# A change to a kernel

A Trainium2 kernel in Tile for eight cores. Each change is traced through the code before it is run; then its result is given, and at the end why.

## The inputs

From the reference program:

~~~python
kernel_name = 'mk_xattn_seq_d2_seqx_r4_65af5c'
~~~

The reference program's inputs, by name, type and shape, before any split over the cores:

~~~text
x: bfloat16 [4, 1024, 256]
ctx_1024: bfloat16 [4, 154, 256]
L0_xattn_Wq1: bfloat16 [256, 256]
L0_xattn_Wkv1: bfloat16 [256, 512]
L0_xattn_Wo1: bfloat16 [256, 256]
L0_xattn_bo1: bfloat16 [256]
L0_xattn_Wq2: bfloat16 [256, 256]
L0_xattn_Wkv2: bfloat16 [256, 512]
L0_xattn_Wo2: bfloat16 [256, 256]
L0_xattn_bo2: bfloat16 [256]
L0_xattn_Wff1: bfloat16 [256, 2048]
L0_xattn_bff1: bfloat16 [2048]
L0_xattn_Wff2: bfloat16 [1024, 256]
L0_xattn_bff2: bfloat16 [256]
L0_xattn_ln1_s: bfloat16 [256]
L0_xattn_ln1_b: bfloat16 [256]
L0_xattn_ln2_s: bfloat16 [256]
L0_xattn_ln2_b: bfloat16 [256]
L0_xattn_ln3_s: bfloat16 [256]
L0_xattn_ln3_b: bfloat16 [256]
L1_xattn_Wq: bfloat16 [256, 256]
L1_xattn_bq: bfloat16 [256]
L1_xattn_Wk: bfloat16 [256, 256]
L1_xattn_bk: bfloat16 [256]
L1_xattn_Wv: bfloat16 [256, 256]
L1_xattn_bv: bfloat16 [256]
~~~

## The kernel

This version passes the check below. Parts that the changes do not touch are left out, as marked.

~~~python
from collections import deque
from concourse import mybir, bass
F32 = mybir.dt.float32
BF = mybir.dt.bfloat16
I32 = mybir.dt.int32
U32 = mybir.dt.uint32
AF = mybir.ActivationFunctionType
ALU = mybir.AluOpType
AX = mybir.AxisListType
ET = mybir.EngineType
EPS = 1e-5
NK = 154
LIMIT = 60.0
def input_shard_spec():
    return {
        "x": (("core_a", "core_b"), None, None),
# ... lines 17 to 93 stand in the diff
    half = pid % 2
    W = lambda n: ins["L0_xattn_" + n]
    L = lambda n: ins["L1_xattn_" + n]
    flow = Flow()
    lead = []
    with (
        tc.sbuf_pool(name="const", bufs=1) as cp,
        tc.sbuf_pool(name="work", bufs=1) as wk,
        tc.sbuf_pool(name="pbuf", bufs=7) as pp,
        tc.psum_pool(name="spool", bufs=2) as sp,
        tc.psum_pool(name="upool", bufs=2) as up,
        tc.psum_pool(name="mpool", bufs=2) as mp,
    ):
        mm = nc.tensor.matmul
        tp = nc.tensor.transpose
        wide = [False]
        turn = [0]
        def ps(dt=F32):
            n = 512 if dt == F32 else 1024
            if wide[0]:
                turn[0] += 1
                if turn[0] % 2:
# ... lines 116 to 192 left out
        def rstd_pow(var, n, tag):
            rs = wk.tile([128, n], F32, name="rs" + tag, tag="rs" + tag, bufs=2)
            ve = wk.tile([128, n], F32, name="ve" + tag, tag="ve" + tag, bufs=2)
            nc.vector.tensor_scalar(ve[:], var, EPS, None, op0=ALU.add)
# ... lines 197 to 203 left out
        def ln1_transpose(i, act=False):
# ... lines 205 to 208 left out
            for k in range(2):
                if act and k:
                    nc.scalar.activation(zT[i][:, k, :], pt[:, k, :], AF.Identity, scale=s1f[:, k : k + 1], bias=b1f[:, k : k + 1])
                else:
                    nc.vector.tensor_scalar(zT[i][:, k, :], pt[:, k, :], s1[:, k : k + 1], b1[:, k : k + 1], op0=ALU.mult, op1=ALU.add)
# ... lines 214 to 219 left out
        def proj_kq0(g):
# ... lines 221 to 223 left out
            flow.made.add(("k", 0, g // 2, g))
        def proj_k(i, gg):
            pk = proj(None, [(wk1p, 2 * gg, i), (wk1p, 2 * gg + 1, i)])
            nc.vector.tensor_copy(kTt[i - 1][gg][:], pk)
            flow.made.add(("k", i, gg))
        def proj_q1(gg):
# ... lines 230 to 232 left out
            flow.made.add(("q1", gg))
        def proj_v(i):
# ... lines 235 to 239 left out
            flow.made.add(("v", i))
        def attn1_items(n, kp_major, ub, done, shift=None):
            c, qs = n // 2, slice(n % 2 * 128, n % 2 * 128 + 128)
            order = [(g, kp) for kp in range(4) for g in range(4)] if kp_major else [(g, kp) for g in range(4) for kp in range(4)]
            utile, left = {}, {g: 4 for g in range(4)}
            span = 4 if kp_major else 2
            todo = []
            def values():
                for g, kp, pt in todo:
                    flow.need(lead[0], ("v", kp))
                    b, a = divmod(g, span)
                    if b not in utile:
                        utile[b] = up.tile([128, 512], F32, name="u", tag="u")
                    u = utile[b][:, 128 * a : 128 * a + 128]
                    for kk in range(2):
                        for j in range(4):
                            mm(
                                u[32 * j : 32 * j + 32, :],
                                lhsT=va[kp][:, kk, 4 * g + j, :],
                                rhs=pt[:, j // 2, j % 2, kk, :],
                                start=left[g] == 4 and kk == 0 and a == 0,
                                stop=left[g] == 1 and kk == 1,
                                skip_group_check=True,
                            )
                    left[g] -= 1
                for g in dict.fromkeys(g for g, _, _ in todo):
                    if g % span == span - 1 and left[g] == 0:
                        gs = list(range(g + 1 - span, g + 1))
                        nc.vector.tensor_copy(ub[:, gs[0] : g + 1, :], utile[g // span][:, 0 : 128 * span].rearrange("p (a n) -> p a n", a=span))
                        done(gs)
                todo.clear()
            def make(g, kp):
                box = {}
                def scores():
                    flow.need(lead[0], ("k", 0, g // 2, g) if kp == 0 else ("k", kp, g // 2))
                    if c == 1:
                        flow.need(lead[0], ("q1", g // 2))
                    st = sp.tile([128, 2, 2, 2, 128], F32, name="s", tag="s")
                    box["s"] = st
                    for kk in range(2):
                        for j in (0, 2, 1, 3):
                            r = slice(64 * (j // 2), 64 * (j // 2) + 64)
                            o = st[:, j // 2, j % 2, kk, :]
                            mm(o, lhsT=kT(kp, g)[r, kk * 128 : (kk + 1) * 128], rhs=qp[c][r, j % 2, g, qs], start=True, stop=shift is None)
                            if shift is not None:
                                mm(o, lhsT=shift[0][:, 4 * g + j, :], rhs=shift[1][:], start=False, stop=True)
# ... lines 286 to 296 stand in the diff
        k2T = cp.tile([128, 4, 160], BF, name="k2T")
        k2r = cp.tile([128, 16, 32], BF, name="k2r")
        k2a = cp.tile([128, 2, 4, 128], BF, name="k2a")
        v2a = cp.tile([128, 16, 32], BF, name="v2a")
        v2r = cp.tile([128, 4, 128], BF, name="v2r")
        tailmask = cp.tile([128, 32], BF, name="tailmask")
        mrow = cp.tile([128, 4, 32], BF, name="mrow")
        m1T = cp.tile([128, 2, 257], BF, name="m1T")
        aL = cp.tile([128, 2, 160], BF, name="aL")
        c0 = cp.tile([128, 160], BF, name="c0")
        vL = cp.tile([128, 2, 256], BF, name="vL")
        wvLT = cp.tile([128, 2, 256], BF, name="wvLT")
        xb1 = cp.tile([128, 4, 256], F32, name="xb1")
        spread = cp.tile([16, 512], BF, name="spread")
        selh = cp.tile([128, 32], BF, name="selh")
        p3s = [cp.tile([128, 160], BF, name=f"p3{t}") for t in range(2)]
        box = {}
        def idle(n):
# ... lines 315 to 321 stand in the diff
            pad(wk2p, wkv2[:, :, 0:256], g)
            g.memset(qp[1][:].bitcast(U32), 0)
            g.memset(k2r[:].bitcast(U32), 0)
            g.memset(k2a[:].bitcast(U32), 0)
            g.memset(v2a[:, :, 16:32], 1.0)
            g.memset(v2r[:], 0.0)
            g.memset(mrow[:], 0.0)
            g.memset(mrow[0:1, :, 0:26], 1.0)
            g.memset(c0[:], 0.0)
        def pool_late():
            g = nc.gpsimd
            for t in range(4):
                g.tensor_tensor(xb1[:, t, :], x_all[:, t, :], bo1[:], op=ALU.add)
            g.memset(spread[:], 1.0)
            g.affine_select(out=spread[:], in_=spread[:], pattern=[[1, 512]], compare_op=ALU.is_ge, fill=0.0, base=0, channel_multiplier=-32)
            g.affine_select(out=spread[:], in_=spread[:], pattern=[[-1, 512]], compare_op=ALU.is_ge, fill=0.0, base=31, channel_multiplier=32)
            g.memset(wq2p[:, :, :, 16:32], 0.0)
            pad(wq2p, wq2[:], g)
            g.memset(selh[:], 1.0)
            g.affine_select(out=selh[:], in_=selh[:], pattern=[[-32, 32]], compare_op=ALU.is_ge, fill=0.0, base=0, channel_multiplier=1)
            g.affine_select(out=selh[:], in_=selh[:], pattern=[[32, 32]], compare_op=ALU.is_ge, fill=0.0, base=31, channel_multiplier=-1)
            for t in range(2):
                g.memset(p3s[t][:, NK:160], 0.0)
        def late_loads():
            for t, ap in ((wo1, W("Wo1")), (wo2, W("Wo2"))):
                nc.gpsimd.memset(t[:], 0.0)
                v = ap.rearrange("(g j i) n -> j i g n", j=4, i=16)
                for j in range(4):
                    nc.sync.dma_start(out=t[32 * j : 32 * j + 16, :, :], in_=v[j])
                if t is wo1:
                    box["s2"], box["b2"] = colvec("s2", W("ln2_s"), nc.sync), colvec("b2", W("ln2_b"), nc.sync)
            box["s3"], box["b3"] = colvec("s3", W("ln3_s"), nc.sync), colvec("b3", W("ln3_b"), nc.sync)
            box["bo2"] = bcast("bo2", W("bo2"))
            box["bff2"] = bcast("bff2", W("bff2"))
            box["wff1"] = wload("wff1", W("Wff1"), 2, 2048, nc.sync)
            box["wff2"] = wload("wff2", W("Wff2"), 8, 256, nc.sync)
            nc.gpsimd.memset(bff1[:], 0.0)
            nc.sync.dma_start(out=bff1[0:1, :], in_=W("bff1")[1024:2048].rearrange("(o n) -> o n", o=1))
            nc.sync.dma_start(out=bff1c[:], in_=W("bff1")[0:1024].rearrange("(k p) -> p k", p=128))
        def ctx_side():
            pt = ps(BF)[:, 0:320].rearrange("p (k n) -> p k n", k=2)
            for k in range(2):
                tp(pt[:, k, 0:128], ctx[:, 0, k * 128 : (k + 1) * 128], ident[:])
                tp(pt[:, k, 128:160], ctx[0:32, 1, k * 128 : (k + 1) * 128], ident[0:32, 0:32])
# ... lines 366 to 372 stand in the diff
                    g = 2 * gg + a
# ... lines 374 to 380 stand in the diff
                nc.gpsimd.tensor_copy(k2a[r, j % 2, :, :], k2T[r, :, 0:128])
            pv = ps()[:, 0:256]
# ... lines 383 to 389 stand in the diff
            mm(pv[:, 256:288], lhsT=mrow[:], rhs=ones[:, 0:32], start=True, stop=True)
            nc.vector.tensor_copy(tailmask[:], pv[:, 256:288])
            v = pv[:, 0:256].rearrange("p (g h d) -> p g h d", g=4, d=16)
            for j in range(4):
                r = slice(32 * j, 32 * j + 32)
# ... lines 395 to 414 stand in the diff
                    mm(pa[:, 160 * f : 160 * f + 160], lhsT=m1T[:, k, f * 128 : (f + 1) * 128], rhs=cT[:, k, :], start=k == 0, stop=k == 1)
            for k in range(2):
# ... lines 417 to 430 stand in the diff
        def norm_max(dst, srcs, n):
            sqs = []
            for ap in srcs:
                m = ap.shape[1]
# ... lines 435 to 447 stand in the diff
            yield from norm_max(mxq[:, 0:1], [kq0[g][:, 1:2, :] for g in range(4)], 256)
# ... lines 449 to 454 stand in the diff
            nc.vector.tensor_reduce(t[:, 1:2], mxq[:], axis=AX.X, op=ALU.max)
            nc.vector.tensor_reduce(t[:, 2:3], mx2[:, 1:5], axis=AX.X, op=ALU.max)
            nc.vector.tensor_tensor(t[:, 3:4], t[:, 0:1], t[:, 1:2], op=ALU.mult)
            nc.vector.tensor_tensor(t[:, 4:5], mx2[:, 0:1], t[:, 2:3], op=ALU.mult)
            ok = wk.tile([128, 2], BF, name="vok", tag="vok")
            nc.vector.tensor_scalar(ok[:], t[:, 3:5], (8.0 * LIMIT) ** 2, None, op0=ALU.is_le)
            pm = ps()
            mm(pm[0:1, 0:2], lhsT=ones[:, 0:1], rhs=ok[:], start=True, stop=True)
# ... lines 463 to 469 stand in the diff
            G, T = us.shape[1], n // 128
            sm = ps()
            for t in range(T):
                for g in range(G):
                    c = 4 * (t * G + g)
                    mm(sm[:, c : c + 4], lhsT=us[:, g, t * 128 : (t + 1) * 128], rhs=ident[:, 16:128:32], start=True, stop=True)
# ... lines 476 to 509 stand in the diff
                mm(po, lhsT=aT[:, g, :], rhs=wo[:, g, :], start=g == 0, stop=g == 3)
            nc.vector.tensor_tensor(xr[:], po, res, op=ALU.add)
        def post(n, aT, sel=None):
            c, t = n // 2, n % 2
            sfx = str(t)
            x1 = wk.tile([128, 256], F32, name="x1", tag="x1" + sfx)
            out_proj(aT[:], wo1, xb1[:, 2 * c + t, :], x1)
            zzT = wk.tile([128, 2, 128], BF, name="zzT", tag="zzT" + sfx, bufs=2)
            yield from layer_norm_T(x1, box["s2"], box["b2"], zzT, sfx)
            x1b = wk.tile([128, 256], F32, name="x1b", tag="x1b" + sfx)
            nc.gpsimd.tensor_tensor(x1b[:], x1[:], box["bo2"][:], op=ALU.add)
            q2 = wk.tile([128, 4, 128], BF, name="q2", tag="q2" + sfx, bufs=2)
            pq = ps().rearrange("p (g n) -> p g n", g=4)
            for g in range(4):
# ... lines 524 to 534 stand in the diff
                    r = slice(32 * (h % 4), 32 * (h % 4) + 32)
                    sx = ps()[:, 0:NK]
                    mm(sx, lhsT=q2[r, h // 4, :], rhs=k2T[r, h // 4, 0:NK], start=True, stop=True)
                    nc.vector.tensor_reduce(m2[:, h : h + 1], sx, axis=AX.X, op=ALU.max, negate=True)
                pt = ps(BF)[0:16, 0:128]
                tp(pt, m2[:], ident[:])
                mT = wk.tile([16, 128], BF, name="mT2", tag="mT2")
                nc.vector.tensor_copy(mT[:], pt)
            last = mT is None
            pr = wk.tile([128, 4, 128], BF, name="pr", tag="pr" + sfx)
            sr = ps().rearrange("p (g n) -> p g n", g=4)
            for g in range(4):
                mm(sr[:, g, :], lhsT=k2r[:, 4 * g : 4 * g + 4, :], rhs=q2[:, g, :], start=True, stop=last)
# ... lines 548 to 554 stand in the diff
                def scores():
                    s = sp.tile([128, 2, 4, 128], F32, name="s", tag="s")
                    bx["s"] = s
                    for a in range(2):
                        g = 2 * gg + a
                        for j in (0, 2, 1, 3):
                            r = slice(64 * (j // 2), 64 * (j // 2) + 64)
                            mm(s[:, j // 2, 2 * a + j % 2, :], lhsT=k2a[r, j % 2, g, :], rhs=q2[r, g, :], start=True, stop=last)
                            if not last:
                                mm(s[:, j // 2, 2 * a + j % 2, :], lhsT=sel[:, 4 * g + j, :], rhs=mT[:], start=False, stop=True)
                def act():
# ... lines 566 to 572 stand in the diff
            for g in range(4):
                mm(u[:, g, :], lhsT=v2r[:, g, :], rhs=pr[:, g, :], start=g == 0, stop=True, skip_group_check=True)
            for g in range(4):
# ... lines 576 to 582 stand in the diff
            out_proj(aT2[:], wo2, x1b[:], x2)
            zzT = wk.tile([128, 2, 128], BF, name="zzT", tag="zzT" + sfx, bufs=2)
            yield from layer_norm_T(x2, box["s3"], box["b3"], zzT, sfx)
            x2b = wk.tile([128, 256], F32, name="x2b", tag="x2b" + sfx)
            nc.gpsimd.tensor_tensor(x2b[:], x2[:], box["bff2"][:], op=ALU.add)
            hT = wk.tile([128, 8, 128], BF, name="hT", tag="hT" + sfx, bufs=2)
            def make_ff(fp):
                bx = {}
                def scores():
                    pf = sp.tile([128, 2, 4, 128], F32, name="s", tag="s")
                    bx["s"] = pf
                    for w, off in ((0, 1024), (1, 0)):
                        for i in range(2):
                            col = off + (2 * fp + i) * 128
                            if w == 0:
                                mm(pf[:, w, i, :], lhsT=bff1[:, col - 1024 : col - 896], rhs=ones[:, 0:128], start=True, stop=False)
                            for k in range(2):
                                mm(pf[:, w, i, :], lhsT=box["wff1"][:, k, col : col + 128], rhs=zzT[:, k, :], start=w == 1 and k == 0, stop=k == 1)
                def act():
                    th = wk.tile([128, 2, 128], BF, name="th", tag="th" + sfx, bufs=2)
                    nc.scalar.activation(th[:], bx["s"][:, 0, 0:2, :], AF.Tanh, scale=0.851)
                    bx["th"] = th
                def after():
                    a = wk.tile([128, 2, 128], BF, name="ga", tag="ga" + sfx, bufs=2)
                    nc.vector.scalar_tensor_tensor(a[:], bx["th"][:], 1.0, bx["s"][:, 0, 0:2, :], op0=ALU.add, op1=ALU.mult)
# ... lines 608 to 617 stand in the diff
            for f in range(8):
# ... lines 619 to 631 stand in the diff
            for k in range(2):
                mm(s, lhsT=x3T[:, k * 128 : (k + 1) * 128], rhs=aL[:, k, 0:NK], start=False, stop=k == 1)
            nm = wk.tile([128, 1], F32, name="nm", tag="nm" + sfx)
            nc.vector.tensor_reduce(nm[:], s, axis=AX.X, op=ALU.max, negate=True)
            p3 = p3s[t]
            sm = wk.tile([128, 1], F32, name="sm", tag="sm" + sfx)
# ... lines 638 to 656 stand in the diff
        b1f = cp.tile([128, 2], F32, name="b1f")
        def finish_groups(n):
            count = [0]
# ... lines 660 to 671 stand in the diff
            def stats(i):
# ... lines 673 to 721 stand in the diff
            nc.vector.memset(mhalf[:], -0.5)
            nc.gpsimd.memset(wq1p[:, :, :, 16:32], 0.0)
            nc.gpsimd.affine_select(out=ident[:], in_=ones[:, 0:128], pattern=[[-1, 128]], compare_op=ALU.is_equal, fill=0.0, base=0, channel_multiplier=1)
            nc.vector.memset(wk1p[:, :, :, 16:32], 0.0)
            nc.gpsimd.memset(qp[0][:].bitcast(U32), 0)
            nc.vector.memset(va[0][:, :, :, 16:32], 1.0)
            pad(wq1p, wq1[:], nc.gpsimd)
            nc.gpsimd.tensor_copy(s1f[:], s1[:])
            nc.gpsimd.tensor_copy(b1f[:], b1[:])
            for i in range(1, 4):
                nc.gpsimd.memset(va[i][:, :, :, 16:32], 1.0)
            wide[0] = True
            warm = ps()
            for _ in range(26):
                mm(warm[:, 0:256], lhsT=ones[:, 0:128], rhs=ones[:], start=True, stop=True)
            ln1_stats(0)
            sd = wk.tile([128, 2], F32, name="sd", tag="sd")
            nc.scalar.activation(sd[:], mv1[:, 0:2, 1], AF.Sqrt, bias=epsc[:])
            dummy = wk.tile([128, 1], F32, name="dummy", tag="dummy")
            nc.scalar.activation(dummy[:], epsc[:], AF.Exp)
            rs0 = wk.tile([128, 2], F32, name="rsq", tag="rsq")
            pad(wk1p, wkv1[:, :, 0:256], nc.vector)
            nc.vector.reciprocal(rs0[:], sd[:])
            ln1_apply(0, nc.vector, rs0)
            ln1_transpose(0, act=True)
            idle(4)
            pk = proj(None, [(wk1p, 0, 0), (wq1p, 0, 0)])
            idle(10)
            nc.vector.tensor_copy(kq0[0][:, 0, :], pk[:, 0, :])
            nc.scalar.copy(kq0[0][:, 1, :], pk[:, 1, :])
            pad_q(0, [0])
            flow.made.add(("k", 0, 0, 0))
            wide[0] = False
            lead.append(flow.add(first(), rank=0))
            items = [it for pair in zip(*(attn1_items(n, True, ub[n], finish_groups(n)) for n in range(2))) for it in pair]
            ahead = items[1].scores
            def second():
                ahead()
                proj_kq0(1)
# ... lines 761 to 776 stand in the diff
            sel = cp.tile([16, 16, 128], BF, name="sel")
            nc.gpsimd.memset(sel[:], 1.0)
            nc.gpsimd.affine_select(out=sel[:], in_=sel[:], pattern=[[-1, 16], [0, 128]], compare_op=ALU.is_equal, fill=0.0, base=0, channel_multiplier=1)
            for n in range(4):
                c, qs = n // 2, slice(n % 2 * 128, n % 2 * 128 + 128)
                m1 = wk.tile([128, 16], BF, name="m1", tag="m1")
                for h in range(16):
                    r = slice(32 * (h % 4), 32 * (h % 4) + 32)
                    s = sp.tile([128, 4, 256], F32, name="s", tag="s")
                    for i in range(4):
                        mm(s[:, i, :], lhsT=qT(c, h // 4)[r, qs], rhs=kT(i, h // 4)[r, :], start=True, stop=True)
                    nc.vector.tensor_reduce(m1[:, h : h + 1], s[:].rearrange("p a n -> p (a n)"), axis=AX.X, op=ALU.max, negate=True)
                pt = ps(BF)[0:16, 0:128]
                tp(pt, m1[:], ident[:])
                mT = wk.tile([16, 128], BF, name="mT", tag="mT")
                nc.vector.tensor_copy(mT[:], pt)
                for it in attn1_items(n, False, ub[n], lambda gs: None, (sel, mT)):
                    it.scores()
                    it.act()
                    it.after()
                for _ in normalize(ub[n][:], aT[n][:], 128):
                    pass
                for _ in post(n, aT[n], sel):
                    pass
        ov = outs[0].rearrange("b s f -> (b s) f").rearrange("(r p t) f -> p r t f", r=8, p=128)
        with tc.collective(replica_groups=[list(range(8))], shared_outs=[every[:]], sems=2) as cc:
# ... lines 803 to 809 left out
~~~

## The check

Each version is built for the chip and then run in the instruction-level simulator with its race detector on. The run must end, and the outputs must be finite and agree with the reference within bounds. A version can fail by a data race, a semaphore race, a deadlock, NaN or inf, wrong values, a read of memory that it has not written, or a refusal by the build. The simulator fills memory that was never written with NaN and refuses most reads of bytes that still belong to an earlier tile. Tile gives a tile its slot at its first write; tiles of one tag take their slots in the order in which the code first writes them, while other ready work may be reordered; a deadlock over slots is found when the kernel is built. The race detector takes semaphore waits and drains, with what follows from them, as order. Queue order serves between TensorE's matmuls and transposes, except in the row-tile case below; on another engine it does not order a compute instruction's write after an earlier compute instruction's read, whatever the distance. It also counts as data races, when nothing orders them, two engines on one PSUM bank and 32-partition quadrant, reads included; two matmuls from different row tiles of one tiling mode into one bank and quadrant; and two Pool instructions in which different Q7 cores both read or both write the same 16 partitions, the cores being counted from each operand's start partition. A wait on an engine's compute instruction covers its earlier compute instructions. Most reads of SBUF or PSUM bytes last written under another tensor's name are refused, padding included.

## Change 1, to the kernel above

~~~diff
--- before.py
+++ after.py
@@ -17,77 +17,111 @@
         "ctx_1024": (("core_a", "core_b"), None, None),
     }
 class Item:
-    def __init__(self, scores, act, after, cost):
-        self.scores, self.act, self.after, self.cost, self.done = scores, act, after, cost, False
+    def __init__(self, scores, act, after, pe=0.26, cost=0.905, after_pe=None, after_dve=0.0):
+        self.scores, self.act, self.after = scores, act, after
+        self.pe, self.cost, self.after_pe, self.after_dve = pe, cost, after_pe, after_dve
+        self.stream = None
 class Flow:
+    SEM, SWITCH = 0.1, 0.11
     def __init__(self):
-        self.now, self.credit = 0.0, 0.0
+        self.pe = self.act = self.dve = 0.0
         self.streams, self.extra = [], deque()
-        self.immediate = False
+        self.slots = deque([0.0, 0.0], maxlen=2)
+        self.banks = deque([0.0, 0.0], maxlen=2)
+        self.mode = None
         self.made = set()
+        self.immediate = self.last = False
+    def add(self, gen, rank=1, delay=0.0):
+        s = [gen, self.pe + delay, rank]
+        self.streams.append(s)
+        return s
+    def use_pe(self, dt, after, mode):
+        start = max(self.pe, after) + (self.SWITCH if mode != self.mode else 0.0)
+        self.mode = mode
+        self.pe = start + dt
+        return self.pe + self.SEM
+    def step(self, s):
+        try:
+            y = next(s[0])
+        except StopIteration:
+            self.streams.remove(s)
+            return
+        if isinstance(y, list):
+            self.extra.extend(y)
+            y[-1].stream = s
+            s[1] = float("inf")
+            return
+        pe, act, dve, lat = y
+        t = s[1]
+        if pe:
+            t = self.use_pe(pe, max(t, self.banks[0]), "m")
+        if act:
+            self.act = max(self.act, t) + act
+            t = self.act + self.SEM
+        if dve:
+            self.dve = max(self.dve, t) + dve
+            t = self.dve + self.SEM
+        if pe:
+            self.banks.append(t)
+        s[1] = t + lat
     def need(self, stream, *what):
         while not self.made.issuperset(what):
-            if self.step(stream) is None:
-                raise AssertionError(what)
-    def add(self, gen, delay=0.0, rank=1):
-        s = [gen, self.now + delay, rank]
-        self.streams.append(s)
-        return s
-    def step(self, s):
-        try:
-            pe, delay = next(s[0])
-        except StopIteration:
-            self.streams.remove(s)
-            return 0.0
-        s[1] = self.now + delay
-        return pe
-    def fill(self, dt):
-        self.credit = min(self.credit + 0.45 * dt, 0.9)
-        before = self.credit
-        for s in sorted(self.streams, key=lambda s: s[2]):
-            if s in self.streams and s[1] <= self.now and self.credit > 0.1:
-                self.credit -= 1.23 * self.step(s)
-        if before - self.credit < 0.13:
-            self.idle(2)
-            self.credit -= 0.13
-    def attend(self, items):
-        items = deque(items)
-        def take():
-            it = self.extra.popleft() if self.extra and items else (items.popleft() if items else None)
-            if it is not None:
-                it.scores()
-            return it
-        ahead = [take(), take()]
-        while ahead[0] is not None:
-            it = ahead.pop(0)
-            it.act()
-            ahead.append(take())
+            self.step(stream)
+    def issue(self, it):
+        it.scores()
+        t = self.use_pe(it.pe, self.slots[0], "s")
+        it.act()
+        self.act = max(self.act, t) + it.cost
+        end = self.act + self.SEM
+        if it.after_pe is None:
             it.after()
-            it.done = True
-            self.now += it.cost
-            self.fill(it.cost)
-    def drain(self):
-        while self.streams or self.extra:
-            while self.extra:
-                it = self.extra.popleft()
-                it.scores()
-                it.act()
-                it.after()
-                it.done = True
-            if self.streams:
-                s = min(self.streams, key=lambda s: s[1])
-                self.now = max(self.now, s[1])
-                self.now += 0.2 * self.step(s)
+            if it.after_dve:
+                self.dve = max(self.dve, end) + it.after_dve
+                end = self.dve + self.SEM
+            self.slots.append(end)
+        else:
+            self.slots.append(end)
+            self.pending.append((end, it))
+        if it.stream is not None:
+            it.stream[1] = end
+    def run(self, items=()):
+        items, self.pending = deque(items), deque()
+        while items or self.extra or self.pending or self.streams:
+            if not items and not self.pending and not self.last:
+                self.last = True
+                self.tail()
+            now = self.pe + 0.02
+            choice = []
+            if items or self.extra:
+                q = self.extra if self.extra else items
+                choice.append((self.slots[0], 0, lambda: self.issue(q.popleft())))
+            if self.pending:
+                choice.append((self.pending[0][0], 1, self.finish))
+            for s in self.streams:
+                if s[1] < float("inf"):
+                    choice.append((s[1], 2 + s[2], lambda s=s: self.step(s)))
+            ready = [c for c in choice if c[0] <= now]
+            if ready:
+                min(ready, key=lambda c: (c[1], c[0]))[2]()
+                continue
+            t = min(c[0] for c in choice)
+            if t - self.pe > 0.3:
+                self.idle(int((t - self.pe) / 0.135))
+            self.pe = max(self.pe, t)
+    def finish(self):
+        end, it = self.pending.popleft()
+        if it.after():
+            t = self.use_pe(it.after_pe, end, "v")
+            if it.after_dve:
+                self.dve = max(self.dve, t) + it.after_dve
     def request(self, *its):
         if self.immediate:
             for it in its:
                 it.scores()
                 it.act()
                 it.after()
-            return
-        self.extra.extend(its)
-        while not its[-1].done:
-            yield 0.0, 0.3
+        else:
+            yield list(its)
 def kernel(tc, ins, outs):
     nc = tc.nc
     pid = nc.sync.partition_id()
@@ -286,11 +320,14 @@
                 def act():
                     p = pp.tile([128, 2, 2, 2, 128], BF, name="p", tag="p")
                     nc.scalar.activation(p[:], box["s"][:], AF.Exp, scale=0.125)
-                    todo.append((g, kp, p))
+                    box["p"] = p
                 def after():
-                    if len(todo) == 2:
-                        values()
-                return Item(scores, act, after, 0.9)
+                    todo.append((g, kp, box["p"]))
+                    if len(todo) < 2:
+                        return False
+                    values()
+                    return True
+                return Item(scores, act, after, after_pe=0.26, after_dve=0.35 if kp == 3 and g % span == span - 1 else 0.0)
             return [make(g, kp) for g, kp in order]
         cT = cp.tile([128, 2, 160], BF, name="cT")
         cTr = cp.tile([128, 2, 4, 32], BF, name="cTr")
@@ -315,7 +352,10 @@
             d = ps()
             for _ in range(n):
                 mm(d[:, 0:256], lhsT=ones[:, 0:128], rhs=ones[:], start=True, stop=True)
-        flow.idle = idle
+        def tail():
+            wide[0] = True
+            flow.banks = deque([0.0] * 4, maxlen=4)
+        flow.idle, flow.tail = idle, tail
         def pool_fills():
             g = nc.gpsimd
             g.memset(wk2p[:, :, :, 16:32], 0.0)
@@ -366,7 +406,7 @@
             nc.vector.tensor_copy(cT[:], pt)
             for j in range(4):
                 nc.gpsimd.tensor_copy(cTr[:, :, j, :], cT[:, :, 128:160])
-            yield 0.2, 1.0
+            yield 0.3, 0, 0.4, 0
             for gg in range(2):
                 pk = ps()[:, 0:320].rearrange("p (a n) -> p a n", a=2)
                 for a in range(2):
@@ -374,7 +414,7 @@
                     for k in range(2):
                         mm(pk[:, a, :], lhsT=wk2p[:, k, 4 * g : 4 * g + 4, :], rhs=cT[:, k, :], start=k == 0, stop=k == 1)
                 nc.vector.tensor_copy(k2T[:, 2 * gg : 2 * gg + 2, :], pk)
-                yield 0.3, 1.0
+                yield 0.33, 0, 0.4, 0
             for j in range(4):
                 r = slice(32 * j, 32 * j + 32)
                 nc.gpsimd.tensor_copy(k2r[r, j:16:4, :], k2T[r, :, 128:160])
@@ -383,7 +423,7 @@
             for k in range(2):
                 mm(pv, lhsT=cT[:, k, 0:128], rhs=wkv2[:, k, 256:512], start=k == 0, stop=k == 1)
             nc.vector.tensor_copy(v2a[:, :, 0:16], pv.rearrange("p (h d) -> p h d", d=16))
-            yield 0.3, 1.0
+            yield 0.27, 0, 0.33, 0.6
             pv = ps()
             for k in range(2):
                 mm(pv[:, 0:256], lhsT=cTr[:, k, :, :], rhs=wkv2[:, k, 256:512], start=k == 0, stop=k == 1)
@@ -395,20 +435,20 @@
                 nc.vector.tensor_copy(v2r[r, :, 32 * j : 32 * j + 16], v[r, :, j, :])
                 for g in range(4):
                     nc.gpsimd.tensor_copy(v2r[r, g, 32 * j + 16 : 32 * j + 32], tailmask[r, 0:16])
-            yield 0.4, 1.0
+            yield 0.4, 0, 0.65, 1.0
             flow.made.add("ctx2")
             for f in range(2):
                 pm = ps()
                 for g in range(2):
                     mm(pm[:, 0:257], lhsT=wkL[:, g, f * 128 : (f + 1) * 128], rhs=wqL[:, g, :], start=g == 0, stop=g == 1)
                 nc.vector.tensor_copy(m1T[:, f, :], pm[:, 0:257])
-                yield 0.3, 1.0
+                yield 0.27, 0, 0.33, 0
             pt = ps(BF)[:, 0:512].rearrange("p (k n) -> p k n", k=2)
             for k in range(2):
                 for g in range(2):
                     tp(pt[:, k, g * 128 : (g + 1) * 128], wvL[:, g, k * 128 : (k + 1) * 128], ident[:])
             nc.vector.tensor_copy(wvLT[:], pt)
-            yield 0.3, 1.0
+            yield 0.3, 0, 0.33, 0
             pa = ps()
             for f in range(2):
                 for k in range(2):
@@ -417,14 +457,14 @@
                 mm(pa[0:1, 320:480], lhsT=m1T[:, k, 256:257], rhs=cT[:, k, :], start=k == 0, stop=k == 1)
             nc.vector.tensor_copy(aL[:], pa[:, 0:320].rearrange("p (f n) -> p f n", f=2))
             nc.vector.tensor_copy(c0[0:1, :], pa[0:1, 320:480])
-            yield 0.4, 1.0
+            yield 0.5, 0, 0.65, 0
             pv = ps().rearrange("p (i n) -> p i n", i=2)
             for i, n in ((0, 128), (1, 32)):
                 for k in range(2):
                     mm(pv[0:n, i, :], lhsT=cT[:, k, i * 128 : i * 128 + n], rhs=wvLT[:, k, :], start=k == 0, stop=k == 1)
             for i, n in ((0, 128), (1, 32)):
                 nc.vector.tensor_tensor(vL[0:n, i, :], pv[0:n, i, :], bv[0:n, :], op=ALU.add)
-            yield 0.4, 1.0
+            yield 0.55, 0, 0.7, 0
         mxk = cp.tile([128, 4], F32, name="mxk")
         mxq = cp.tile([128, 2], F32, name="mxq")
         mx2 = cp.tile([128, 8], F32, name="mx2")
@@ -435,13 +475,14 @@
                 sq = wk.tile([128, m, n], BF, name="sq", tag=f"sq{m}_{n}", bufs=5 - m if m < 4 else 2)
                 nc.vector.tensor_tensor(sq[:], ap, ap, op=ALU.mult)
                 sqs += [sq[:, a, :] for a in range(m)]
-            yield 0.0, 1.2
+            yield 0, 0, 0.8, 0
             pm = ps()[:, 0:n]
             for g in range(4):
                 mm(pm[32 * g : 32 * g + 32, :], lhsT=selh[:], rhs=sqs[g], start=True, stop=True)
             nc.vector.tensor_reduce(dst, pm, axis=AX.X, op=ALU.max)
-            yield 0.35, 0.0
+            yield 0.25, 0, 0.3, 0
         def guard1():
+            flow.need(lead[0], "ctx2")
             for i in range(4):
                 srcs = [kq0[g][:, 0:1, :] for g in range(4)] if i == 0 else [kTt[i - 1][gg][:] for gg in range(2)]
                 yield from norm_max(mxk[:, i : i + 1], srcs, 256)
@@ -449,6 +490,12 @@
             yield from norm_max(mxq[:, 1:2], [q1t[gg][:] for gg in range(2)], 256)
             yield from norm_max(mx2[:, 0:1], [k2T[:]], 160)
         flag = cp.tile([1, 2], I32, name="flag")
+        bounds = [0]
+        def counted(gen):
+            yield from gen
+            bounds[0] += 1
+            if bounds[0] == 5:
+                yield from verdict()
         def verdict():
             t = wk.tile([128, 8], F32, name="vd", tag="vd")
             nc.vector.tensor_reduce(t[:, 0:1], mxk[:], axis=AX.X, op=ALU.max)
@@ -463,7 +510,7 @@
             nok = wk.tile([1, 2], F32, name="nok", tag="nok")
             nc.vector.tensor_copy(nok[:], pm[0:1, 0:2])
             nc.vector.tensor_scalar(flag[:, 0:1], nok[:, 0:1], nok[:, 1:2], None, op0=ALU.add)
-            yield 0.1, 1.0
+            yield 0.1, 0, 0.2, 0
         o_all = cp.tile([128, 4, 256], BF, name="o_all")
         every = cp.tile([128, 8, 4, 256], BF, name="every")
         def normalize(us, aT, n):
@@ -476,34 +523,34 @@
             rc = wk.tile([128, T, 4 * G], BF, name="rc", tag=f"rc{G}{T}", bufs=3)
             with nc.allow_low_precision(reason="softmax normalizer in bf16"):
                 nc.vector.reciprocal(rc[:], sm[:, 0 : 4 * T * G].rearrange("p (t h) -> p t h", t=T))
-            yield 0.1, 0.6
+            yield 0.08, 0, 0.17, 0
             pr = ps(BF)
             for t in range(T):
                 tp(pr[0 : 4 * G, t * 128 : (t + 1) * 128], rc[:, t, :], ident[:])
             rT = wk.tile([4 * G, n], BF, name="rT", tag=f"rT{G}{n}", bufs=3)
             nc.vector.tensor_copy(rT[:], pr[0 : 4 * G, 0:n])
-            yield 0.1, 0.6
+            yield 0.1, 0, 0.2, 0
             rb = ps()
             for g in range(G):
                 mm(rb[:, g * n : (g + 1) * n], lhsT=spread[0 : 4 * G, g * 128 : (g + 1) * 128], rhs=rT[:], start=True, stop=True)
             nc.vector.tensor_tensor(aT, us, rb[:, 0 : G * n].rearrange("p (g n) -> p g n", g=G), op=ALU.mult)
-            yield 0.2, 0.9
+            yield 0.07 * G, 0, 0.15 * G, 0
         def layer_norm_T(xr, s, b, zzT, sfx):
             mv = wk.tile([128, 2], F32, name="mv", tag="mv" + sfx, bufs=2)
             st = wk.tile([128, 6], F32, name="st", tag="st", bufs=4)
             nc.vector.bn_stats(st[:], xr[:])
             nc.vector.bn_aggr(mv[:], st[:])
             rs = rstd_pow(mv[:, 1:2], 1, "l" + sfx)
-            yield 0.43, 2.2
+            yield 0.53, 0, 0.85, 0.75
             zz = wk.tile([128, 256], BF, name="zz", tag="zz" + sfx, bufs=2)
             nc.vector.tensor_scalar(zz[:], xr[:], mv[:, 0:1], rs[:], op0=ALU.subtract, op1=ALU.mult)
-            yield 0.0, 0.4
+            yield 0, 0, 0.33, 0
             pt = ps(BF)
             for k in range(2):
                 tp(pt[:, k * 128 : (k + 1) * 128], zz[:, k * 128 : (k + 1) * 128], ident[:])
             for k in range(2):
                 nc.vector.tensor_scalar(zzT[:, k, :], pt[:, k * 128 : (k + 1) * 128], s[:, k : k + 1], b[:, k : k + 1], op0=ALU.mult, op1=ALU.add)
-            yield 0.1, 0.8
+            yield 0.15, 0, 0.53, 0
         def out_proj(aT, wo, res, xr):
             po = ps()[:, 0:256]
             for g in range(4):
@@ -524,11 +571,11 @@
                 for k in range(2):
                     mm(pq[:, g, :], lhsT=wq2p[:, k, 4 * g : 4 * g + 4, :], rhs=zzT[:, k, :], start=k == 0, stop=k == 1)
             nc.vector.tensor_copy(q2[:], pq)
-            yield 0.43, 1.0
+            yield 0.53, 0, 0.6, 0
             mT = None
             flow.need(lead[0], "ctx2")
             if sel is None:
-                flow.add(norm_max(mx2[:, 1 + 2 * c + t : 2 + 2 * c + t], [q2[:]], 128), 0.5, rank=2)
+                flow.add(counted(norm_max(mx2[:, 1 + n : 2 + n], [q2[:]], 128)), rank=3)
             else:
                 m2 = wk.tile([128, 16], BF, name="m2", tag="m2")
                 for h in range(16):
@@ -548,7 +595,7 @@
                 if not last:
                     mm(sr[:, g, :], lhsT=spread[:, g * 128 : (g + 1) * 128], rhs=mT[:], start=False, stop=True)
             nc.scalar.activation(pr[:], sr, AF.Exp, scale=0.125)
-            yield 0.25, 0.0
+            yield 0.27, 0.48, 0, 0
             p2 = []
             def make(gg):
                 bx = {}
@@ -566,7 +613,7 @@
                     p = pp.tile([128, 2, 4, 128], BF, name="p", tag="p")
                     nc.scalar.activation(p[:], bx["s"][:], AF.Exp, scale=0.125)
                     p2.append(p)
-                return Item(scores, act, lambda: None, 0.9)
+                return Item(scores, act, lambda: None)
             yield from flow.request(make(0), make(1))
             us = wk.tile([128, 4, 128], BF, name="us2", tag="us2" + sfx, bufs=2)
             u = ps().rearrange("p (g n) -> p g n", g=4)
@@ -576,7 +623,7 @@
                 for j in range(4):
                     mm(u[32 * j : 32 * j + 32, g, :], lhsT=v2a[:, 4 * g + j, :], rhs=p2[g // 2][:, j // 2, 2 * (g % 2) + j % 2, :], start=False, stop=True, skip_group_check=True)
             nc.vector.tensor_copy(us[:], u)
-            yield 0.7, 1.0
+            yield 0.55, 0, 0.6, 0
             aT2 = wk.tile([128, 4, 128], BF, name="aT2", tag="aT2" + sfx)
             yield from normalize(us[:], aT2[:], 128)
             x2 = wk.tile([128, 256], F32, name="x2", tag="x2" + sfx)
@@ -608,10 +655,9 @@
                     for i in range(2):
                         f = 2 * fp + i
                         nc.vector.scalar_tensor_tensor(hT[:, f, :], bx["s"][:, 1, i, :], bff1c[:, f : f + 1], a[:, i, :], op0=ALU.add, op1=ALU.mult)
-                return Item(scores, act, after, 0.5)
+                return Item(scores, act, after, pe=0.66, cost=0.265, after_dve=0.87)
             for fp in range(4):
                 yield from flow.request(make_ff(fp))
-                yield 0.0, 0.6
             x3 = wk.tile([128, 256], F32, name="x3", tag="x3" + sfx)
             x3b = wk.tile([128, 256], BF, name="x3b", tag="x3b" + sfx)
             pf = ps()[:, 0:256]
@@ -619,13 +665,13 @@
                 mm(pf, lhsT=hT[:, f, :], rhs=box["wff2"][:, f, :], start=f == 0, stop=f == 7)
             nc.vector.scalar_tensor_tensor(x3b[:], pf, 0.5, x2b[:], op0=ALU.mult, op1=ALU.add)
             nc.vector.scalar_tensor_tensor(x3[:], pf, 0.5, x2b[:], op0=ALU.mult, op1=ALU.add)
-            yield 0.85, 1.0
+            yield 1.05, 0, 0.67, 0
             pt = ps(BF)[:, 0:256]
             for k in range(2):
                 tp(pt[:, k * 128 : (k + 1) * 128], x3b[:, k * 128 : (k + 1) * 128], ident[:])
             x3T = wk.tile([128, 256], BF, name="x3T", tag="x3T" + sfx)
             nc.vector.tensor_copy(x3T[:], pt)
-            yield 0.1, 0.7
+            yield 0.15, 0, 0.33, 0
             flow.need(lead[0], "ctx")
             s = ps()[:, 0:NK]
             mm(s, lhsT=ones[:, 0:128], rhs=c0[:, 0:NK], start=True, stop=False)
@@ -638,19 +684,19 @@
             nc.scalar.activation(p3[:, 0:NK], s, AF.Exp, bias=nm[:], accum_out=sm[:])
             ri = wk.tile([128, 1], F32, name="ri", tag="ri" + sfx)
             nc.vector.reciprocal(ri[:], sm[:])
-            yield 0.25, 1.2
+            yield 0.25, 0.4, 0.35, 0.2
             pt2 = ps(BF)
             tp(pt2[:, 0:128], p3[:, 0:128], ident[:])
             tp(pt2[0:32, 128:256], p3[:, 128:160], ident[:])
             p3T = wk.tile([128, 256], BF, name="p3T", tag="p3T" + sfx)
             nc.vector.tensor_copy(p3T[:, 0:128], pt2[:, 0:128])
             nc.vector.tensor_copy(p3T[0:32, 128:256], pt2[0:32, 128:256])
-            yield 0.15, 0.8
+            yield 0.15, 0, 0.28, 0
             pf2 = ps()[:, 0:256]
             mm(pf2, lhsT=p3T[:, 0:128], rhs=vL[:, 0, :], start=True, stop=False)
             mm(pf2, lhsT=p3T[0:32, 128:256], rhs=vL[0:32, 1, :], start=False, stop=True)
             nc.vector.scalar_tensor_tensor(o_all[:, 2 * c + t, :], pf2, ri[:], x3[:], op0=ALU.mult, op1=ALU.add)
-            yield 0.2, 0.6
+            yield 0.27, 0, 0.34, 0
         ub = [cp.tile([128, 4, 128], BF, name=f"ub{n}") for n in range(4)]
         aT = [cp.tile([128, 4, 128], BF, name=f"aT{n}") for n in range(4)]
         s1f = cp.tile([128, 2], F32, name="s1f")
@@ -660,12 +706,13 @@
             def after(gs):
                 us, dst = ub[n][:, gs[0] : gs[-1] + 1, :], aT[n][:, gs[0] : gs[-1] + 1, :]
                 def run():
-                    yield 0.0, 0.6
+                    yield 0, 0, 0, 0.9
+                    flow.need(lead[0], "late")
                     yield from normalize(us, dst, 128)
                     count[0] += len(gs)
                     if count[0] == 4:
-                        flow.add(post(n, aT[n]))
-                flow.add(run())
+                        flow.add(post(n, aT[n]), rank=1 + 0.1 * n)
+                flow.add(run(), rank=1)
             return after
         rs = {}
         def first():
@@ -673,49 +720,47 @@
                 ln1_stats(i)
                 rs[i] = rstd_pow(mv1[:, 2 * i : 2 * i + 2, 1], 2, f"p{i}")
             proj_kq0(2)
-            idle(8)
-            yield 0.43, 0.0
+            yield 0.53, 0, 1.15, 0
             ln1_apply(1, nc.vector, rs[1])
+            yield 0, 0, 0.53, 0
             ln1_transpose(1)
-            idle(4)
-            yield 0.3, 0.0
+            yield 0.15, 0, 0.65, 0
             proj_kq0(3)
-            yield 0.43, 0.0
+            yield 0.53, 0, 1.15, 0
             stats(2)
-            yield 0.6, 0.0
+            yield 0, 0, 0.95, 0.8
             proj_k(1, 0)
-            yield 0.43, 0.0
+            yield 0.53, 0, 0.6, 0
             proj_k(1, 1)
             ln1_apply(2, nc.vector, rs[2])
-            yield 0.43, 0.0
+            yield 0.53, 0, 1.15, 0
             proj_v(1)
             stats(3)
-            yield 0.43, 0.0
+            yield 0.53, 0, 1.5, 0.8
             ln1_transpose(2)
             pool_fills()
-            yield 0.3, 0.0
+            yield 0.15, 0, 0.65, 0
             ln1_apply(3, nc.vector, rs[3])
-            yield 0.4, 0.0
+            yield 0, 0, 0.53, 0
             ln1_transpose(3)
-            yield 0.3, 0.0
+            yield 0.15, 0, 0.65, 0
             for i in range(2, 4):
                 proj_k(i, 0)
-                yield 0.43, 0.0
+                yield 0.53, 0, 0.6, 0
                 proj_k(i, 1)
-                yield 0.43, 0.0
+                yield 0.53, 0, 0.6, 0
                 proj_v(i)
-                yield 0.43, 0.0
-                if i == 2:
-                    yield 0.6, 0.0
+                yield 0.53, 0, 0.6, 0
             pool_late()
             late_loads()
-            yield 0.0, 0.0
+            flow.made.add("late")
+            yield 0, 0, 0, 0
             for gg in range(2):
                 proj_q1(gg)
-                yield 0.43, 0.0
+                yield 0.53, 0, 1.4, 0
             yield from ctx_side()
             flow.made.add("ctx")
-            yield 0.0, 0.0
+            yield 0, 0, 0, 0
         with tc.manual_schedule(engines={ET.PE, ET.Activation, ET.DVE, ET.Pool}):
             nc.vector.memset(ones[:], 1.0)
             nc.vector.memset(epsc[:], EPS)
@@ -761,16 +806,16 @@
                 proj_v(0)
                 ln1_stats(1)
                 rs[1] = rstd_pow(mv1[:, 2:4, 1], 2, "p1")
-                idle(6)
+                flow.pe += 1.0
+                flow.dve += 2.8
             items[1].scores = second
-            flow.add(guard1(), 28.0, rank=2)
+            flow.add(counted(guard1()), rank=3, delay=28.0)
             for n in range(2, 4):
                 items += attn1_items(n, False, ub[n], finish_groups(n))
-            flow.attend(items)
-            wide[0] = True
-            flow.drain()
-            flow.add(verdict())
-            flow.drain()
+            flow.pe = flow.act = 9.3
+            flow.dve = 9.6
+            flow.run(items)
+            assert bounds[0] == 5
         count = nc.values_load(flag[0:1, 0:1], min_val=0, max_val=256)
         with tc.If(count < 256):
             flow.immediate = True
~~~

### Trace

1. Hunks in order.
- `Item`/`Flow`: a new host-side model that picks emission order; `add`, `need`, `request`, `run`, `issue`, `finish` are rewritten.
- `attn1_items`: `todo.append` moves from `act` to `after`; this touches tag "p" (7 buffers), "s" (2) and "u" (2).
- `tail`: sets `wide[0]`, which changes where `ps()` allocates.
- `ctx_side`, `normalize`, `layer_norm_T`, `post`, `first`: yields become 4-tuples.
- `guard1`: gains `need("ctx2")`. `counted` starts `verdict` when `bounds` reaches 5.
- `post`: the `mx2` column index becomes `1 + n`, the `norm_max` stream gets rank 3, and `Item` costs change.
- `finish_groups`: gains `need("late")` and a rank per post.
- `first`: idles are removed, yields added, and `made.add("late")` appears.
- Main: initial clocks, `flow.run(items)`, an assertion.

2. Do all yields match `pe, act, dve, lat = y`? `norm_max`, `normalize`, `layer_norm_T`, `post`, `ctx_side`, `first` and `verdict` all yield four values. `request` yields `list(its)`, caught by `isinstance(y, list)`. With `immediate` set, `request` yields nothing and calls `scores`, `act`, `after` directly, so the fallback `for _ in post(...)` still runs. There `after` appends to `todo` and fires at 2; 16 items are an even count, so nothing is left over.

3. Does `run` end? A stream that yielded a list has time `inf`, but its items are then in `extra`. Issuing the last one executes `it.stream[1] = end`. So whenever a stream is at `inf`, `extra` offers a finite choice, and `min(c[0] for c in choice)` is never over an empty list. The loop goes on until `streams` is empty, so guard1 and four posts' bounds all finish: `bounds[0]` is 5, and the fifth runs `verdict` after every `mxk`, `mxq` and `mx2[:, 0:5]` column has been emitted. Column `1 + n` equals the old `1 + 2 * c + t`, since n = 2c + t.

4. Could `need` re-enter a running generator? It steps only `lead[0]`, whose body `first`/`ctx_side` prints no `need`. Callers are items, posts, guard1 and `run()` in `finish_groups`. A finished lead has already added "late", "ctx2" and "ctx", so `next` is not called on it again.

5. First trips. `flow.pe = flow.act = 9.3`, `slots = [0, 0]`. Item 0: scores and act; PE reaches 9.67, ACT ends near 10.68. `slots[0]` is still 0.0, so item 1 comes next with priority 0: `second` runs `ahead()`, `proj_kq0(1)`, `proj_v(0)`, `ln1_stats(1)` and sets `rs[1]`. Lead has priority 2 and cannot run earlier, so `ln1_apply(1, nc.vector, rs[1])` finds its key. Item 2 needs `("k", 0, 0, 1)`, for which `proj_kq0(1)` executes the add of `("k", 0, g // 2, g)`.

6. Slots of "s": each `issue` emits scores and act together, so when item n takes a slot, item n-2's reader is already emitted. For feed-forward items `after` also reads `bx["s"]`; `after_pe is None` makes it run inside the same `issue`. The two buffers suffice.

7. Slots of "p": the `after` of an attention item is now deferred. Can more than seven be live? After issuing item n, its end is about PE + 1.2, so a third issue in a row usually has to wait while older `pending` entries become ready and finish first. Across a PE jump caused by `need` (item 8, `("k", 1, 0)`): `todo` may hold items 4 and 5, `pending` 6 and 7, and 8 and 9 are issued: six tiles. Item 12 is the next to need a new key. Later, posts 0 and 1 hold two `p2` tiles each, plus about two pending and one in `todo`: seven. That is tight. B's second item must wait for A's last to end, at which time A's stream becomes ready to read its pair. An eighth write would likely only hold ACT until a PE read emitted soon afterwards. No certain cycle follows.

8. Slots of "u": n = 0 and 1 use one tile each (`span` 4). `pending` is FIFO, so n = 2 reaches `up.tile` only after both have emitted `tensor_copy(ub...)`. For n = 2 and 3 the two halves are sequential. `tail()` runs only with `not items and not self.pending`, so every `utile` is evacuated before `ps()` widens. The body of `ps` is partly left out; its use of the wide flag is unchanged.

9. `ps()` tiles across yields: each use (normalize `sm`, `pr`, `rb`; post `pq`, `sr`, `u`, `pf`; norm_max `pm`) writes and reads before yielding. `need("ctx")` and `need("ctx2")` stand before the next `ps()`. In `values`, `need` may emit lead work, but only an "u" tile is open. No half-used tile can be overtaken.

10. Idle tiles have no reader. Could a following matmul on the same bank be from another row tile of one mode? Idle uses all 128 rows, as does `selh`; the 32- and 64-row users are in other modes. Between TensorE writes queue order then serves.

11. Post tags by `t`: posts 0 and 2 share single buffers, such as "x2b0". By the model's sums a post takes about 28 µs, while n = 2 ends about 20 µs after n = 0 and 1. Post 2 thus starts during post 0's feed-forward. Post 2 writes x2b roughly 16 µs into its chain, well after post 0's `x3` read; post 0 also has the lower rank, 1.0 against 1.2. "zzT" and "hT" have two buffers. The overlap does not reach a single-buffered tile's last reader on these sums.

12. Tag "sq4_128" has two buffers, and these streams are now rank 3, starved while anything else is ready. Could post 2's square be emitted before post 0's matmuls? It would need posts 0's and 1's bounds to wait some 20 µs. PE demand in that window is high but has gaps while posts wait on DVE, and among rank 3 the earlier time goes first. The host clocks cannot be run fully by hand; this stays a possible deadlock, not a shown one.

13. First writes before reads: `need("late")` guarantees `xb1`, `box["s2"]`, `spread` and `wq2p` before any normalize or post. guard1's `need("ctx2")` comes after `proj_q1` and the `k2T` copies in lead's order, so `q1t`, `kTt` and `k2T` exist. `pool_late` fills `p3s` padding and `selh`. These close on "late" and "ctx2".

14. Races: the rewrite adds no engine instruction of a new kind or operand; only order and idle counts change, and the dependencies remain tracked from emission order. SBUF allocations are unchanged.

15. Weighing: no certain fault appears. The riskiest places are the "p" and "sq4_128" buffers under the new order, where an unlucky order would show as a deadlock at build. The "p" count is held by `self.slots.append(end)` and by `finish` being taken once `slots[0]` lies ahead. The forecast is a pass, with deadlock as the main alternative.

Verdict before the run: it passes the check (chance of passing: 73 in 100).

### Result

The version passed the check.

## Why change 1 passed

A near version read memory that it had not written, or went out of bounds:

~~~text
concourse.bass_interp.WorkerFailure: Worker process crashed during simulation: 1 (exit code 1), 2 (exit code 1), 3 (exit code 1), 4 (exit code 1), 5 (exit code 1), 6 (exit code 1), 7 (exit code 1), 8 (exit code 1)
Worker 1 raised RuntimeError: Attempt to read data for sbuf tensor selh_196 (id: 70) accessed memory that's uninitialized
(The other workers' errors are in this exception's `raised`, and on stderr.)
~~~

From that version to this one:

~~~diff
--- before.py
+++ after.py
@@ -483,4 +483,5 @@
             yield 0.25, 0, 0.3, 0
         def guard1():
+            flow.need(lead[0], "ctx2")
             for i in range(4):
                 srcs = [kq0[g][:, 0:1, :] for g in range(4)] if i == 0 else [kTt[i - 1][gg][:] for gg in range(2)]
@@ -707,4 +708,5 @@
                 def run():
                     yield 0, 0, 0, 0.9
+                    flow.need(lead[0], "late")
                     yield from normalize(us, dst, 128)
                     count[0] += len(gs)
@@ -752,4 +754,5 @@
             pool_late()
             late_loads()
+            flow.made.add("late")
             yield 0, 0, 0, 0
             for gg in range(2):
~~~

Under `manual_schedule` the listed engines keep the order of emission, and that order comes from a host-side clock model, which this change rewrites. The easiest thing to break was a stream emitting a read before the lead stream had emitted the write.

In the near version only `delay=28.0` and the streams' pacing decide when `guard1` starts. Its `norm_max` runs `mm(pm[32 * g : 32 * g + 32, :], lhsT=selh[:], ...)`, while `selh` is first written by `g.memset(selh[:], 1.0)` in `pool_late`, called from `first`. A read emitted ahead of its write has no earlier write to depend on, so no wait is made.

The near version's message, `sbuf tensor selh_196 ... accessed memory that's uninitialized`, shows that happening. It does not name the reader. In the printed code `selh` is read only by the `affine_select` calls in `pool_late`, after the memset, and by `norm_max`. The posts' bounds are added after `flow.need(lead[0], "ctx2")`, a mark that the lead sets after `pool_late()`, which leaves `guard1`.

Here `flow.need(lead[0], "ctx2")` in `guard1` steps the lead past `pool_late()`, `proj_q1` and the `k2T` copies before any bound is emitted. `flow.need(lead[0], "late")`, with `flow.made.add("late")` after `late_loads()`, does the same for `spread`, `xb1` and `box["s2"]`. No run shows a fault on those.

In the earlier kernel only the 28.0 delay and the stream pacing kept `guard1` late enough. The rule comes from the stated check and the message.

On a chip. No chip run of this version is shown, and a pass in the simulator leaves that open.

The trace in hindsight. The forecast was right. Step 13 decided it: it names "ctx2" and "late" and puts `selh` under `pool_late`, which is what the near version's message bears out.

Step 7 (seven "p" buffers, an eighth write only holding ACT), step 11 (28 µs and 20 µs) and step 12 (`sq4_128`, two buffers) rested on estimates of the model's clock, not on a full run of it. The pass settles that the built order neither deadlocks on those slots nor races under the detector. Step 9 rested partly on the left-out body of `ps`, as step 8 says of the widened allocation.

To carry over. When emission order is handed to a host-side timing model, check for each stream that reads a tile written by another stream that something puts the write first: a `need` on a mark set after the write, a counter such as `bounds[0]`, or adding the reading stream only after the write; a delay constant does not secure it.
